# PSUM bank layout and semaphore waits of the GRU mixing stage (layer 1 output, layer 2 projections)

A Trainium2 kernel in raw Bass, reviewed for correctness before it was run.

## The reference

~~~python
import numpy as np
import jax
import jax.numpy as jnp
def _softmax(x, axis=-1):
    return jax.nn.softmax(x, axis=axis)
def _gelu(x):
    return jax.nn.gelu(x, approximate=True)
def _silu(x):
    return jax.nn.silu(x)
def _sigmoid(x):
    return jax.nn.sigmoid(x)
def _layernorm(x, axis=-1, eps=1e-05):
    m = jnp.mean(x, axis=axis, keepdims=True)
    v = jnp.var(x, axis=axis, keepdims=True)
    return (x - m) / jnp.sqrt(v + eps)
def _scatter_add(tgt, idx, src, axis=0):
    return tgt.at[idx].add(src)
def _segment_sum(src, seg, n):
    return jax.ops.segment_sum(src, seg, n)
kernel_name = 'mk_gnn_preln_d4_gnn_r16_d17c29'
def setup_inputs(seed: int=0):
    np.random.seed(seed)
    _w = jnp.asarray
    def _rec_inputs():
        import jax
        import jax.numpy as jnp
        _gk = jax.random.key(seed)
        x = -0.0003713 + 1 * jax.random.normal(jax.random.fold_in(_gk, 1), (6250, 256), jnp.float32)
        _s = jax.random.randint(jax.random.fold_in(_gk, 2), (50000,), 0, 6250, jnp.int32)
        _d = jax.random.randint(jax.random.fold_in(_gk, 3), (50000,), 0, 6250, jnp.int32)
        _loop = jnp.arange(6250, dtype=jnp.int32)
        src = jnp.concatenate([_s, _d, _loop])
        dst = jnp.concatenate([_d, _s, _loop])
        _o = jnp.argsort(dst, stable=True)
        src = src[_o]
        dst = dst[_o]
        edge_type_8 = jax.random.randint(jax.random.fold_in(_gk, 13), (106250,), 0, 8, jnp.int32)
        return (x, src, dst, edge_type_8)
    x, src, dst, edge_type_8 = _rec_inputs()
    def _L0_gnn_setup():
        import jax, jax.numpy as jnp
        import numpy as np
        N_NODES = 3125
        N_EDGES = 50000
        DIM = 256
        HEADS = 8
        DIM_OUT = 32
        key = jax.random.key(seed)
        ks = jax.random.split(key, 9)
        s = 1.0 / np.sqrt(DIM)
        inner = HEADS * DIM_OUT
        return {'x': jax.random.normal(ks[0], (N_NODES, DIM), dtype=jnp.float32), 'Wq': jax.random.uniform(ks[1], (DIM, inner), jnp.float32, -s, s), 'bq': jax.random.uniform(ks[2], (inner,), jnp.float32, -s, s), 'Wk': jax.random.uniform(ks[3], (DIM, inner), jnp.float32, -s, s), 'bk': jax.random.uniform(ks[4], (inner,), jnp.float32, -s, s), 'Wv': jax.random.uniform(ks[5], (DIM, inner), jnp.float32, -s, s), 'bv': jax.random.uniform(ks[6], (inner,), jnp.float32, -s, s), 'src': jax.random.randint(ks[7], (N_EDGES,), 0, N_NODES), 'dst': jax.random.randint(ks[8], (N_EDGES,), 0, N_NODES)}
    _L0_gnn_all = _L0_gnn_setup()
    _L0_gnn_in = {k: v for k, v in _L0_gnn_all.items() if k in ('Wq', 'bq', 'Wk', 'bk', 'Wv', 'bv')}
    del _L0_gnn_all
    def _L1_gnn_setup():
        import jax, jax.numpy as jnp
        import numpy as np
        N = 3125
        DIM = 256
        E = 50000
        def _srgnn_conv(x, W, b, src, dst, num_nodes):
            xl = x @ W.T + b
            msgs = xl[src]
            agg = jax.ops.segment_sum(msgs, dst, num_segments=num_nodes)
            cnt = jax.ops.segment_sum(jnp.ones((src.shape[0],), x.dtype), dst, num_segments=num_nodes)
            return agg / jnp.maximum(cnt, 1.0)[:, None]
        key = jax.random.key(seed)
        ks = jax.random.split(key, 11)
        stdv = 1.0 / np.sqrt(DIM)
        u = lambda k, shape: jax.random.uniform(k, shape, jnp.float32, -stdv, stdv)
        hidden = jax.random.normal(ks[0], (N, DIM), jnp.float32)
        edge_index = jax.random.randint(ks[1], (2, E), 0, N, jnp.int64)
        return {'hidden': hidden, 'edge_index': edge_index, 'W_in': u(ks[2], (DIM, DIM)), 'b_in': u(ks[3], (DIM,)), 'W_out': u(ks[4], (DIM, DIM)), 'b_out': u(ks[5], (DIM,)), 'W_ih': u(ks[6], (3 * DIM, 2 * DIM)), 'b_ih': u(ks[7], (3 * DIM,)), 'W_hh': u(ks[8], (3 * DIM, DIM)), 'b_hh': u(ks[9], (3 * DIM,))}
    _L1_gnn_all = _L1_gnn_setup()
    _L1_gnn_in = {k: v for k, v in _L1_gnn_all.items() if k in ('W_in', 'b_in', 'W_out', 'b_out', 'W_ih', 'b_ih', 'W_hh', 'b_hh')}
    del _L1_gnn_all
    def _L2_gnn_setup():
        import jax, jax.numpy as jnp
        import numpy as np
        N = 3125
        E = 50000
        DIN = 256
        DOUT = 256
        R = 8
        key = jax.random.key(seed)
        k1, k2, k3, k4, k5, k6 = jax.random.split(key, 6)
        h = jax.random.normal(k1, (N, DIN), dtype=jnp.float32)
        weight = jax.random.normal(k2, (R, DIN, DOUT), dtype=jnp.float32) * (1.0 / np.sqrt(DIN))
        sl_w = jax.random.normal(k3, (DOUT, DIN), dtype=jnp.float32) * (1.0 / np.sqrt(DIN))
        sl_b = jax.random.normal(k4, (DOUT,), dtype=jnp.float32) * 0.01
        edge_index = jax.random.randint(k5, (2, E), 0, N, dtype=jnp.int32)
        edge_type = jax.random.randint(k6, (E,), 0, R, dtype=jnp.int32)
        return {'h': h, 'weight': weight, 'sl_w': sl_w, 'sl_b': sl_b, 'edge_index': edge_index, 'edge_type': edge_type, 'num_nodes': N}
    _L2_gnn_all = _L2_gnn_setup()
    _L2_gnn_in = {k: v for k, v in _L2_gnn_all.items() if k in ('weight', 'sl_w', 'sl_b')}
    del _L2_gnn_all
    def _L3_gnn_setup():
        import jax, jax.numpy as jnp
        import numpy as np
        N_NODES = 6250
        N_EDGES = 100000
        D_IN = 256
        HEADS = 8
        D_HEAD = 32
        NEG_SLOPE = 0.2
        BN_EPS = 1e-05
        key = jax.random.key(seed)
        ks = jax.random.split(key, 8)
        x = jax.random.normal(ks[0], (N_NODES, D_IN), dtype=jnp.float32)
        edge_index = jax.random.randint(ks[1], (2, N_EDGES), 0, N_NODES, dtype=jnp.int32)
        W = jax.random.normal(ks[2], (D_IN, HEADS * D_HEAD), dtype=jnp.float32) / np.sqrt(D_IN)
        att_src = jax.random.normal(ks[3], (HEADS, D_HEAD), dtype=jnp.float32) / np.sqrt(D_HEAD)
        att_dst = jax.random.normal(ks[4], (HEADS, D_HEAD), dtype=jnp.float32) / np.sqrt(D_HEAD)
        bias = jax.random.normal(ks[5], (HEADS * D_HEAD,), dtype=jnp.float32) * 0.01
        gamma = jnp.ones((HEADS * D_HEAD,), dtype=jnp.float32)
        beta = jnp.zeros((HEADS * D_HEAD,), dtype=jnp.float32)
        return {'x': x, 'edge_index': edge_index, 'W': W, 'att_src': att_src, 'att_dst': att_dst, 'bias': bias, 'gamma': gamma, 'beta': beta}
    _L3_gnn_all = _L3_gnn_setup()
    _L3_gnn_in = {k: v for k, v in _L3_gnn_all.items() if k in ('W', 'att_src', 'att_dst', 'bias', 'gamma', 'beta')}
    del _L3_gnn_all
    return {'x': x, 'src': src, 'dst': dst, 'edge_type_8': edge_type_8, 'L0_gnn_Wq': _L0_gnn_in['Wq'], 'L0_gnn_bq': _L0_gnn_in['bq'], 'L0_gnn_Wk': _L0_gnn_in['Wk'], 'L0_gnn_bk': _L0_gnn_in['bk'], 'L0_gnn_Wv': _L0_gnn_in['Wv'], 'L0_gnn_bv': _L0_gnn_in['bv'], 'L1_gnn_W_in': _L1_gnn_in['W_in'], 'L1_gnn_b_in': _L1_gnn_in['b_in'], 'L1_gnn_W_out': _L1_gnn_in['W_out'], 'L1_gnn_b_out': _L1_gnn_in['b_out'], 'L1_gnn_W_ih': _L1_gnn_in['W_ih'], 'L1_gnn_b_ih': _L1_gnn_in['b_ih'], 'L1_gnn_W_hh': _L1_gnn_in['W_hh'], 'L1_gnn_b_hh': _L1_gnn_in['b_hh'], 'L2_gnn_weight': _L2_gnn_in['weight'], 'L2_gnn_sl_w': _L2_gnn_in['sl_w'], 'L2_gnn_sl_b': _L2_gnn_in['sl_b'], 'L3_gnn_W': _L3_gnn_in['W'], 'L3_gnn_att_src': _L3_gnn_in['att_src'], 'L3_gnn_att_dst': _L3_gnn_in['att_dst'], 'L3_gnn_bias': _L3_gnn_in['bias'], 'L3_gnn_gamma': _L3_gnn_in['gamma'], 'L3_gnn_beta': _L3_gnn_in['beta']}
def reference(x, src, dst, edge_type_8, L0_gnn_Wq, L0_gnn_bq, L0_gnn_Wk, L0_gnn_bk, L0_gnn_Wv, L0_gnn_bv, L1_gnn_W_in, L1_gnn_b_in, L1_gnn_W_out, L1_gnn_b_out, L1_gnn_W_ih, L1_gnn_b_ih, L1_gnn_W_hh, L1_gnn_b_hh, L2_gnn_weight, L2_gnn_sl_w, L2_gnn_sl_b, L3_gnn_W, L3_gnn_att_src, L3_gnn_att_dst, L3_gnn_bias, L3_gnn_gamma, L3_gnn_beta):
    import jax
    import jax.numpy as jnp
    def _L0_gnn_ref(x, Wq, bq, Wk, bk, Wv, bv, src, dst):
        import jax, jax.numpy as jnp
        import numpy as np
        N_NODES = 3125
        N_EDGES = 50000
        DIM = 256
        HEADS = 8
        DIM_OUT = 32
        n = x.shape[0]
        q = (x @ Wq + bq).reshape(n, HEADS, DIM_OUT)
        k = (x @ Wk + bk).reshape(n, HEADS, DIM_OUT)
        v = (x @ Wv + bv).reshape(n, HEADS, DIM_OUT)
        scores = jnp.einsum('ehd,ehd->eh', q[src], k[dst]) / jnp.sqrt(jnp.asarray(DIM_OUT, dtype=x.dtype))
        m = jax.ops.segment_max(scores, dst, num_segments=n)
        m = jnp.where(jnp.isfinite(m), m, 0.0)
        e = jnp.exp(scores - m[dst])
        z = jax.ops.segment_sum(e, dst, num_segments=n)
        p = e / jnp.maximum(z[dst], 1e-16)
        out = jax.ops.segment_sum(v[src] * p[:, :, None], dst, num_segments=n)
        return out.reshape(n, HEADS * DIM_OUT)
    def _L1_gnn_ref(hidden, edge_index, W_in, b_in, W_out, b_out, W_ih, b_ih, W_hh, b_hh):
        import jax, jax.numpy as jnp
        import numpy as np
        N = 3125
        DIM = 256
        E = 50000
        def _srgnn_conv(x, W, b, src, dst, num_nodes):
            xl = x @ W.T + b
            msgs = xl[src]
            agg = jax.ops.segment_sum(msgs, dst, num_segments=num_nodes)
            cnt = jax.ops.segment_sum(jnp.ones((src.shape[0],), x.dtype), dst, num_segments=num_nodes)
            return agg / jnp.maximum(cnt, 1.0)[:, None]
        src, dst = (edge_index[0], edge_index[1])
        n = hidden.shape[0]
        input_in = _srgnn_conv(hidden, W_in, b_in, src, dst, n)
        input_out = _srgnn_conv(hidden, W_out, b_out, dst, src, n)
        inputs = jnp.concatenate([input_in, input_out], axis=-1)
        gi = inputs @ W_ih.T + b_ih
        gh = hidden @ W_hh.T + b_hh
        i_r, i_i, i_n = jnp.split(gi, 3, axis=-1)
        h_r, h_i, h_n = jnp.split(gh, 3, axis=-1)
        reset_gate = jax.nn.sigmoid(i_r + h_r)
        input_gate = jax.nn.sigmoid(i_i + h_i)
        new_gate = jnp.tanh(i_n + reset_gate * h_n)
        return (1.0 - input_gate) * hidden + input_gate * new_gate
    def _L2_gnn_ref(h, weight, sl_w, sl_b, edge_index, edge_type, num_nodes):
        import jax, jax.numpy as jnp
        import numpy as np
        N = 3125
        E = 50000
        DIN = 256
        DOUT = 256
        R = 8
        src, dst = (edge_index[0], edge_index[1])
        hW = jnp.einsum('nd,rde->rne', h, weight)
        msg = hW[edge_type, src]
        m = jax.ops.segment_sum(msg, dst, num_segments=num_nodes)
        deg = jax.ops.segment_sum(jnp.ones_like(dst, dtype=h.dtype), dst, num_segments=num_nodes)
        deg = jnp.maximum(deg, 1.0)[:, None]
        return h @ sl_w.T + sl_b + m / deg
    def _L3_gnn_ref(x, edge_index, W, att_src, att_dst, bias, gamma, beta):
        import jax, jax.numpy as jnp
        import numpy as np
        N_NODES = 6250
        N_EDGES = 100000
        D_IN = 256
        HEADS = 8
        D_HEAD = 32
        NEG_SLOPE = 0.2
        BN_EPS = 1e-05
        N = x.shape[0]
        H, D = att_src.shape
        xh = (x @ W).reshape(N, H, D)
        a_src = jnp.einsum('nhd,hd->nh', xh, att_src)
        a_dst = jnp.einsum('nhd,hd->nh', xh, att_dst)
        loops = jnp.arange(N, dtype=edge_index.dtype)
        src = jnp.concatenate([edge_index[0], loops])
        dst = jnp.concatenate([edge_index[1], loops])
        e = jax.nn.leaky_relu(a_src[src] + a_dst[dst], NEG_SLOPE)
        m = jax.ops.segment_max(e, dst, num_segments=N)
        e = jnp.exp(e - m[dst])
        denom = jax.ops.segment_sum(e, dst, num_segments=N)
        alpha = e / denom[dst]
        msg = xh[src] * alpha[:, :, None]
        out = jax.ops.segment_sum(msg, dst, num_segments=N).reshape(N, H * D) + bias
        mean = jnp.mean(out, axis=0)
        var = jnp.var(out, axis=0)
        out = (out - mean) * jax.lax.rsqrt(var + BN_EPS) * gamma + beta
        return out + x
    edge_index = jnp.stack([src, dst])
    h = jnp.maximum(_layernorm(x, axis=-1), 0.0)
    x = x + _L0_gnn_ref(h, L0_gnn_Wq, L0_gnn_bq, L0_gnn_Wk, L0_gnn_bk, L0_gnn_Wv, L0_gnn_bv, src, dst)
    h = jnp.maximum(_layernorm(x, axis=-1), 0.0)
    x = x + _L1_gnn_ref(h, edge_index, L1_gnn_W_in, L1_gnn_b_in, L1_gnn_W_out, L1_gnn_b_out, L1_gnn_W_ih, L1_gnn_b_ih, L1_gnn_W_hh, L1_gnn_b_hh)
    h = jnp.maximum(_layernorm(x, axis=-1), 0.0)
    x = x + _L2_gnn_ref(h, L2_gnn_weight, L2_gnn_sl_w, L2_gnn_sl_b, edge_index, edge_type_8, 6250)
    h = jnp.maximum(_layernorm(x, axis=-1), 0.0)
    x = x + _L3_gnn_ref(h, edge_index, L3_gnn_W, L3_gnn_att_src, L3_gnn_att_dst, L3_gnn_bias, L3_gnn_gamma, L3_gnn_beta)
    return x
_drawn_inputs = setup_inputs
def setup_inputs(seed=0):
    import zlib
    import numpy as np
    out = dict(_drawn_inputs(seed))
    spreads = {'L3_gnn_gamma': (1.0, 0.2), 'L3_gnn_beta': (0.0, 0.1)}
    factors = {'L0_gnn_Wq': 4.43,
     'L0_gnn_bq': 8.0,
     'L0_gnn_Wk': 4.563,
     'L0_gnn_bk': 8.0,
     'L1_gnn_b_in': 8.0,
     'L1_gnn_b_out': 7.361,
     'L1_gnn_b_ih': 4.593,
     'L1_gnn_b_hh': 6.729,
     'L2_gnn_sl_b': 8.0,
     'L3_gnn_bias': 8.0}
    for name, (base, spread) in spreads.items():
        noise = np.random.default_rng([zlib.crc32(name.encode()), seed]).standard_normal(out[name].shape)
        drawn = base * np.exp(spread * noise) if base else spread * noise
        out[name] = jnp.asarray(drawn.astype(out[name].dtype))
    for name, factor in factors.items():
        out[name] = (out[name] * factor).astype(out[name].dtype)
    return out
~~~

## The kernel before

This version failed with a data race:

~~~text
PsumBankConflict: PSUM bank conflict (core 0): DVE READ(psum) and the earlier PE WRITE(psum) both use PSUM bank 2, partitions 0-31, and nothing orders them: the earlier instruction is PE instruction #10202 and engine DVE is only synchronized with PE instructions through #10199. Two engines may not access one 2048-byte PSUM bank within the same 32-partition quadrant at the same time, reads included and whether or not their bytes overlap (here partitions 0-2 on PE and 0-127 on DVE): the bank is one single-ported RAM per partition and the hardware does not arbitrate. On trn2 the NEFF runs to completion and NRT reports TRAINIUM_NC_ERROR_TYPE_PSUM_COLLISION (NRT_EXEC_COMPLETED_WITH_ERR, code 1004), a colliding read can return corrupted data and a colliding Activation or DVE write is mostly dropped; measured for every pairing of a PE write, an Activation read or write and a DVE read or write in one block, clean across quadrants and across banks. Order the two with a semaphore wait, or put them on different banks. (neuron-cc's scheduler fences such pairs, in a pass concourse does not run; Tile serializes the accesses to each PSUM bank.)
Prior Instruction I-136964 :  PE Matmult out=[dt.float32@psum_set+1280:[[4096, 3], [1, 128]]] in=[dt.float32@ident_set:[[128, 128], [1, 128]], dt.float32@rows_set+7213:[[8320, 128], [1, 3]]] start_tensor_calc=True stop_tensor_calc=True tile_size=(128, 32) tile_position=(0, 0)  update:S[gt_ps]++1
[cut]
~~~

Parts that the change does not touch are left out, as marked.

~~~python
from contextlib import ExitStack
import numpy as np
import concourse.bass as bass
from concourse import mybir
F32, I32, U8, BF16 = mybir.dt.float32, mybir.dt.int32, mybir.dt.uint8, mybir.dt.bfloat16
ALU, ACT, AX = mybir.AluOpType, mybir.ActivationFunctionType, mybir.AxisListType
DVE = mybir.EngineType.DVE
PE = mybir.EngineType.PE
P = 128
N, D, HEADS, DH, RELS, EDGES = 6250, 256, 8, 32, 8, 106250
TILES = 50
NP = TILES * P
COLS = 16 * -(-EDGES // (16 * P))
SLOTS = 880
GROUP = 8
RING = 16
ITERS = SLOTS // RING
ACCW = D + HEADS
KHW = D + 1
ROW = 2 * D + HEADS
BIG = 2.0 ** 126
HW = DH + 1
MIDS = 4 * D
# ... lines 24 to 49 left out
def build(nc, ctx, a, out):
    def sb(name, shape, dt=F32):
        return ctx.enter_context(nc.sbuf_tensor(name, shape, dt))
    def sem(name):
        return ctx.enter_context(nc.semaphore(name))
    def dram(name, shape, dt=F32):
        return nc.dram_tensor(name, shape, dt).ap()
# ... lines 57 to 102 left out
    psum = ctx.enter_context(nc.psum_tensor("psum", [P, 8, 512], F32))
# ... lines 104 to 110 left out
    def now(i, p, n=2):
        return n * i + p + n + 1
    def prev(i, p, n=2):
        return n * i + p + 1
    progs = {k: [] for k in ("sync", "gpsimd", "vector", "scalar", "tensor")}
# ... lines 116 to 120 left out
    KEYS, EROWS = 1024, P * COLS // 1024
    FIRST_K, LAST_K = 10, 17
    TILE_BIT, NODE_BIT = 24, 16
# ... lines 124 to 130 left out
    MASKS = 4
    mask = [kh[0:EROWS, 8 * KEYS + k * KEYS // 2:8 * KEYS + (k + 1) * KEYS // 2].bitcast(BF16) for k in range(MASKS)]
    PROWS = P - EROWS
    PBLK = KEYS // P
# ... lines 135 to 144 left out
    PHASES = LAST_K - FIRST_K
# ... lines 146 to 149 left out
    CONSTS = 8
# ... lines 151 to 184 left out
    def merge(c, to, of, d, flip=False, hi=None):
        v = nc.vector
        lo, hi = blocks(of, d)[:, :, 0], blocks(of, d)[:, :, 1] if hi is None else hi
        to_lo, to_hi = blocks(to, d)[:, :, 0], blocks(to, d)[:, :, 1]
        c.step(v.tensor_tensor(to_lo, lo, hi[:, :, ::-1] if flip else hi, ALU.min))
        c.then(v.tensor_tensor(to_hi, hi, lo[:, :, ::-1] if flip else lo, ALU.max))
    def ps_cols(half):
# ... lines 192 to 194 left out
    def const_vector(dve):
# ... lines 196 to 210 left out
        c.step(v.tensor_copy(part_i, part_f))
        c.then(v.tensor_scalar(tile1_pad, tile1_pad, 63.0, None, ALU.min))
        c.step(v.tensor_copy(tile1_pad_i, tile1_pad))
        for m in range(PHASES):
# ... lines 215 to 265 left out
    SORTED = (sum(range(1, FIRST_K + 1)) + sum(range(FIRST_K + 1, LAST_K + 1)) + PHASES) % 2
# ... lines 267 to 290 left out
    GROUPS = SLOTS // GROUP
# ... lines 292 to 316 left out
    def reload_vector(dve):
# ... lines 318 to 333 left out
        c.step(v.tensor_copy(dl[:, :], local_i))
        c.step(v.tensor_scalar(tile_i, tile1_s[64:65, :], -1.0, float(TILES - 1), ALU.add, ALU.min))
        c.step(v.memset(new_tile[:, 0:1], 1))
        c.step(v.tensor_tensor(new_tile[:, 1:], tile1_s[:, 1:], tile1_s[:, 0:SLOTS - 1], ALU.not_equal))
# ... lines 338 to 348 left out
    TI = TILES // 2
# ... lines 350 to 362 left out
    var_ready, std_ready, norm_ready = sem("var_ready"), sem("std_ready"), sem("norm_ready")
    turn_ps, ht_ready, proj_ps = sem("turn_ps"), sem("ht_ready"), sem("proj_ps")
    act_evac, dve_evac = sem("act_evac"), sem("dve_evac")
    a_ready, b_ready = sem("a_ready"), sem("b_ready")
# ... lines 367 to 380 left out
    def stream(sp, lo, table, outputs, used):
        def load(i, p):
            sp.wait_ge(used, prev(i, p))
            sp.dma_start(xb[p], tile_rows(table, 2 * (i - lo) + p)).then_inc(x_in[p], 16)
        def step(i, p, more):
# ... lines 386 to 413 left out
    def turned_relu(act, ip, p):
        act.wait_ge(turn_ps, now(ip, p))
        nc.scalar.activation(ht[p], psum[:, p, 0:D], ACT.Relu).then_inc(ht_ready, 1)
    def project(to, p, w, width, at, size, bias=None):
        for k in range(2):
# ... lines 419 to 432 left out
    def l0_sync(sp):
# ... lines 434 to 442 left out
        def load(i, p):
            sp.wait_ge(b_ready, prev(i, p))
            sp.dma_start(xb[p], tile_rows(a["x"], 2 * i + p)).then_inc(x_in[p], 16)
        stored = 0
# ... lines 447 to 504 left out
    def l0_tensor(pe):
        def step(i, p, ni, np_):
            pe.wait_ge(ht_ready, now(i, p))
            pe.wait_ge(a_ready, prev(i, p))
            project(psum[:, 2 + p, :], p, wts, W0, 0, 2 * D, brow[:, 0:2 * D]).then_inc(qv_ps, 1)
            if ni is not None:
                turn(pe, ni, np_)
            pe.wait_ge(dve_evac, prev(i, p))
            project(psum[:, 4 + p, 0:D], p, wts, W0, 2 * D, D, brow[:, 2 * D:3 * D]).then_inc(proj_ps, 1)
        pe.wait_ge(weights_sem, 32)
        turn(pe, 0, 0)
        tile_loop(pe, 0, step)
    HOTS = 6
# ... lines 518 to 523 left out
    def gather(pool, j, b, table, width, index):
        pool.wait_ge(agg_done, prev(j, b, RING))
        nc.gpsimd.indirect_dma_start(rows[:, b, 0:width], None, table,
                                     bass.IndirectOffsetOnAxis(index, 0)).then_inc(ring[b], 16)
# ... lines 528 to 532 left out
    def one_hots(dve, j, s0, h, to=oh, local=dl):
        if to is oh:
            dve.wait_ge(agg_done, prev(j, h * GROUP + GROUP - 1, RING))
        nc.vector.tensor_tensor(
            to[:, h], iota_row[:, :].unsqueeze(1).to_broadcast([P, GROUP, P]),
# ... lines 538 to 564 left out
    GH = GROUP * HEADS
    score = att_place(GH)
    shift = att_place(GH)
    BESTW, TOPW = GROUP * (HEADS + 1), 9 * HEADS
# ... lines 569 to 616 left out
    def attention(k, ka, dot, table, width, vat):
# ... lines 618 to 748 left out
        def keep_turned(act, j, h):
            i = j - shift_j
            act.wait_ge(oht_ps, now(i, h))
            act.wait_ge(max_ps, prev(i, h))
            if dot:
                act.wait_ge(key_ps, prev(i, 4 * h + 3, 8))
                nc.scalar.copy(oht[:, h].rearrange("p g e -> p (g e)"), ps_turn).then_inc(oht_sb, 1)
            nc.scalar.copy(oht16[:, h].rearrange("p g e -> p (g e)"), ps_turn).then_inc(oht16_sb, 1)
        def source_scores(act, j, h):
            act.wait_ge(shifted, prev(j - shift_j, h))
            for b in range(GROUP):
                act.wait_ge(ring[h * GROUP + b], landed(j))
            ends = rows[:, h * GROUP:(h + 1) * GROUP, vat:vat + ACCW].rearrange("p s (h d) -> p s h d", d=HW)
            nc.scalar.copy(score[h].rearrange("p (h s) -> p s h", s=GROUP), ends[:, :, :, DH]).then_inc(score_ready, 1)
        def widen(act, j, h):
            act.wait_ge(hot_in[h], 16 * (j - shift_j + 1))
            act.wait_ge(agg_done, prev(j, h * GROUP + GROUP - 1, RING))
            nc.scalar.copy(oh[:, h].rearrange("p g e -> p (g e)"),
                           oh16[:, h].rearrange("p g e -> p (g e)")).then_inc(wide_ready, 1)
        def marks_of(act, j, h):
            i = j - shift_j
            act.wait_ge(scan_ready, prev(i, h))
            nc.scalar.mul(seg[h], starts[:, bass.ds(2 * (j - lo) + h, 1), :].rearrange("p a e -> p (a e)"),
                          -BIG)
            act.wait_ge(best_ps, prev(i, h))
            nc.scalar.mul(best[h][:, GH:], last[:, bass.ds(slot(j, h), GROUP)], BIG).then_inc(seg_ready, 1)
            act.wait_ge(max_ready, prev(i, h))
            nc.scalar.mul(h9(mark[h][:, 0:9 * HEADS])[:, :, 1:9],
                          new_tile[:, bass.ds(slot(j, h), GROUP)].unsqueeze(1).to_broadcast([P, HEADS, GROUP]),
                          -BIG).then_inc(mark_ready, 1)
        def carry_top(act, j, h):
            act.wait_ge(fall_ready, prev(j - shift_j, h))
            act.wait_ge(max_ready, now(j - shift_j, h - 1))
            nc.scalar.copy(h9(found[h])[:, :, 0], h9(top[1 - h])[:, :, 8]).then_inc(carried, 1)
        def fetch_halves(act, j, h):
            act.wait_ge(shifted, prev(j - shift_j, h))
            tiles = slot_tiles(mybir.EngineType.Activation, slot(j, h), GROUP)
            for s in range(GROUP):
# ... lines 787 to 1142 left out
    def sort_by_source(dve, c):
# ... lines 1144 to 1230 left out
        c.step(v.tensor_copy(out_dl, local_i))
        c.then(v.tensor_scalar(out_tile_i, tile1_s[64:65, :], -1.0, float(TILES - 1), ALU.add, ALU.min))
        yield None
        for k in range(5):
# ... lines 1235 to 1249 left out
    EACH = SLOTS // TILES
# ... lines 1251 to 1277 left out
    def l1_gpsimd(pool):
        pool.wait_ge(ones_set, 1)
        for n in range(2 * SLOTS):
            s = n % SLOTS
            if n == SLOTS:
                pool.wait_ge(by_source, 1)
            index = src_i if n < SLOTS else out_src_i
            gather(pool, K1 + n // RING, n % RING, h1_tab, D, index[:, s:s + 1])
    def l1_vector(dve):
        v, c = nc.vector, v_own.bind(dve)
        def halve(t, phase):
            if t >= TILES:
                return
            p, total = t % 2, acc3[:, t:t + 1, 0:KHW].rearrange("p a f -> p (a f)")
            if phase == 0:
                if t >= 2:
                    dve.wait_ge(half_ps, t - 1)
                c.step(v.tensor_scalar_min(marks6[:, p, 3:6], total[:, D:].to_broadcast([P, 3]), 1.0))
                c.step(v.tensor_scalar_max(g_max[:, p:p + 1], total[:, D:], 1.0))
            if phase == 1:
                c.wait()
                c.step(v.reciprocal(rdeg[:, t:t + 1], g_max[:, p:p + 1]))
            if phase == 2:
                c.wait()
                v.tensor_scalar(g_gin[:, p], total[:, 0:D], rdeg[:, t:t + 1], None, ALU.mult).then_inc(half_ready, 1)
        v.memset(rows[:, :, D:KHW], 1.0).then_inc(ones_set, 1)
        c.step(v.memset(marks6, 1.0))
        one_hots(dve, K1, 0, 0)
        one_hots(dve, K1, 0, 1)
        c.then(v.memset(acc[:, :], 0.0))
        sorting = sort_by_source(dve, c)
        for n in range(2 * SLOTS):
            j, b, s = K1 + n // RING, n % RING, n % SLOTS
            if b == 0:
                tiles = slot_tiles(DVE, s, RING, tile_i if n < SLOTS else out_tile_i)
            accumulate(dve, j, b, tiles[b], KHW, sums=acc3 if n < SLOTS else kh3)
            after = n + GROUP
            if n % GROUP == 2 and n > GROUP and after < 2 * SLOTS:
                one_hots(dve, K1 + after // RING, after % SLOTS // RING * RING, after % RING // GROUP,
                         local=dl if after < SLOTS else out_dl)
            if n % 2 and n < SLOTS:
                due[n] = next(sorting, None)
            if n >= SLOTS:
                halve(*divmod(n - SLOTS, EACH))
        assert next(sorting, "end") == "end"
        dve.wait_ge(acc_done, now(K1 + 2 * ITERS - 1, RING - 1, RING))
    def l1_scalar(act):
        for m in range(PHASES):
            for half, d in enumerate((1 << m, KEYS // 2)):
                act.wait_ge(cols_turned, 2 * PHASES + 2 * m + half + 1)
                nc.scalar.copy(upper(half, d), blocks(ps_cols(half), d)[:, :, 1]).then_inc(upper_kept, 1)
        for k in range(TILES):
            p = k % 2
            act.wait_ge(half_ps, k + 1)
            nc.scalar.copy(g_turned[p], psum[:, 0, :].rearrange("p (c f) -> p c f", f=D))
            nc.scalar.copy(marks_row[p], psum[0:6, 1, 0:P]).then_inc(half_sb, 1)
            act.wait_ge(part_ps, k + 1)
            if k >= 2:
                act.wait_ge(part_out[p], 16 * (k // 2))
            nc.scalar.copy(g_part[p][:, 0:2], psum[:, 2, :].rearrange("p (c f) -> p c f", f=D))
            nc.scalar.copy(g_part[p][:, 2:4], psum[:, 3, :].rearrange("p (c f) -> p c f", f=D)).then_inc(part_sb, 1)
    def l1_tensor(pe):
        t = nc.tensor
        def gates_of(k, phase):
            p = k % 2
            turned = [g_turned[p][:, b // 2, b % 2 * P:(b % 2 + 1) * P] for b in range(4)]
            weight = [folded[:, 0], folded[:, 1], w_hh[:, 0], w_hh[:, 1]]
            if phase == 4:
                pe.wait_ge(half_ready, k + 1)
                pe.wait_ge(h_in[p], 16 * (k // 2 + 1))
                pe.wait_ge(half_sb, k)
                for b in range(2):
                    t.transpose(psum[:, 0, b * P:(b + 1) * P], g_gin[:, p, b * P:(b + 1) * P], ident[:, :])
            elif phase == 5:
                for b in range(2):
                    t.transpose(psum[:, 0, D + b * P:D + (b + 1) * P], g_h[:, p, b * P:(b + 1) * P], ident[:, :])
                t.matmul(psum[0:6, 1, 0:P], marks6[:, p], ident[:, :], start=True, stop=True).then_inc(half_ps, 1)
            elif 8 <= phase < 12:
                if phase == 8:
                    pe.wait_ge(half_sb, k + 1)
                    pe.wait_ge(part_sb, k)
                b = phase - 8
                t.matmul(psum[:, 2, :], turned[b], weight[b][:, 0:2 * D], start=b == 0, stop=False)
            elif phase == 12:
                t.matmul(psum[:, 2, :], marks_row[p], gb_in[:, 0:2 * D], start=False, stop=True)
                t.matmul(psum[:, 3, 0:D], turned[0], weight[0][:, 2 * D:], start=True, stop=False)
            elif phase == 13:
                t.matmul(psum[:, 3, 0:D], turned[1], weight[1][:, 2 * D:], start=False, stop=False)
                t.matmul(psum[:, 3, 0:D], marks_row[p], gb_in[:, 2 * D:3 * D], start=False, stop=True)
            elif phase == 14:
                t.matmul(psum[:, 3, D:], turned[2], weight[2][:, 2 * D:], start=True, stop=False)
                t.matmul(psum[:, 3, D:], turned[3], weight[3][:, 2 * D:], start=False, stop=False)
                t.matmul(psum[:, 3, D:], marks_row[p], gb_in[:, 3 * D:], start=False, stop=True).then_inc(part_ps, 1)
            else:
                return False
            return True
        def count(n):
            pe.wait_ge(mask_ready, TILES - 1 + n + 1)
            for b in range(PBLK):
                mm = t.matmul(psum[:, 4, n:n + 1], mask[n % MASKS][:, b * P:(b + 1) * P], one_b[0:EROWS],
                              start=b == 0, stop=b == PBLK - 1)
            mm.then_inc(mask_used, 1)
        def count_pads():
            pe.wait_ge(cnt_ready, 2)
            by_row = tcount.rearrange("p (r b) -> p r b", b=PBLK)
            for b in range(PBLK):
                mm = t.matmul(psum[0:PROWS, 4, 64 + b:64 + b + 1], by_row[:, :, b], ones[:, 0:1], start=True, stop=True)
            mm.then_inc(pads_ps, 1)
        def turn_keys(n, at):
            pe.wait_ge(cols_ready, 2 * PHASES + n + 1)
            for b in range(PBLK):
                mm = t.transpose(ps_cols(n % 2)[:, b * P:(b + 1) * P], keys[at][:, b * P:(b + 1) * P], ident[:, :])
            mm.then_inc(cols_turned, 1)
        def turn_slots():
            pe.wait_ge(cols_ready, 4 * PHASES + 1)
            for s in range(GROUP):
                mm = t.transpose(psum[:, s // 4, (s % 4) * P:(s % 4 + 1) * P], sorted_f[:, s * P:(s + 1) * P], ident[:, :])
            mm.then_inc(slots_turned, 1)
        pe.wait_ge(ones_set, 1)
        for n in range(2 * SLOTS):
            j, b = K1 + n // RING, n % RING
            if n % GROUP == 0:
                pe.wait_ge(oh_ready, 2 * (j - K1) + b // GROUP + 1)
            pe.wait_ge(ring[b], landed(j))
            aggregate(pe, j, b, 0, KHW)
            if n < SLOTS or (n - SLOTS) // EACH >= TILES or not gates_of(*divmod(n - SLOTS, EACH)):
                keep_warm(psum[:, 5, :], 1)
            what, at = due.get(n - 1) or (None, None)
            if what == "count":
                count(at)
            if what == "pads":
                count_pads()
            if what == "turn":
                turn_keys(*at)
            if what == "slots":
                turn_slots()
    stage_of(sync=l1_sync, gpsimd=l1_gpsimd, vector=l1_vector, scalar=l1_scalar, tensor=l1_tensor)
    place[0] = common_end
    gx = xb
    gh, gpart, gout, gturned, gpre, gnew, gcand = (carve(n) for n in (D, 4 * D, D, D, 2 * D, D, D))
    cmax, cinv, marks3 = (carve(n) for n in (1, 1, 3))
    marks3_row = [m[0:3] for m in marks_row]
    CHUNKS = [(0, 512), (512, 512), (1024, 512), (1536, 512), (2048, 256)]
    ON_ACT = 3
    g_in, old_in = ([sem(f"{n}{p}") for p in range(2)] for n in ("g_in", "old_in"))
    pre_ready, base_ready, gt_ps, gt_sb, gate_ps = (
        sem(n) for n in ("pre_ready", "base_ready", "gt_ps", "gt_sb", "gate_ps"))
    gate_sum, new_sum, gate_sb, new_ready, cand_ready, step_ready = (
        sem(n) for n in ("gate_sum", "new_sum", "gate_sb", "new_ready", "cand_ready", "step_ready"))
    x2_ready, xs_ready, chunk_ps, chunk_act = (sem(n) for n in ("x2_ready", "xs_ready", "chunk_ps", "chunk_act"))
    ps_out, ps_norm, ps_gate = psum[:, 0, 0:D], psum[:, 0, D:], psum[:, 1, :]
    ps_new, ps_marks = psum[:, 2, 0:D], psum[0:3, 2, D:D + P]
    def at_tile(t, stages=2):
        return stages * TI + t // 2, t % 2
    def mix_sync(sp):
        def load(t):
            i, p = at_tile(t)
            if t >= 2:
                sp.wait_ge(step_ready, t - 1)
            sp.dma_start(gpart[p], tile_rows(part_tab, t)).then_inc(g_in[p], 16)
            sp.dma_start(gh[p], tile_rows(h1_tab, t)).then_inc(old_in[p], 16)
            if t >= 2:
                sp.wait_ge(xs_ready, t - 1)
                sp.wait_ge(norm_ready, prev(i, p))
            sp.dma_start(gx[p], tile_rows(x1_tab, t)).then_inc(x_in[p], 16)
        load(0)
        load(1)
        for t in range(TILES):
            i, p = at_tile(t)
            if t + 2 < TILES:
                load(t + 2)
            sp.wait_ge(chunk_act, ON_ACT * (t + 1))
            sp.wait_ge(a_ready, now(i, p))
            sp.dma_start(hw_tab[t * P * RELS:(t + 1) * P * RELS, :].rearrange("(n r) f -> n (r f)", r=RELS),
                         hwb[p]).then_inc(out_a[p], 16)
            sp.wait_ge(b_ready, now(i, p))
            sp.dma_start(tile_rows(xs_tab, t), xsb[p]).then_inc(out_b[p], 16)
        for p in range(2):
            sp.wait_ge(out_a[p], 16 * (3 * TI + 1))
            sp.wait_ge(out_b[p], 16 * (2 * TI + 1))
    def mix_gpsimd(pool):
        g = nc.gpsimd
        def base(t):
            i, p = at_tile(t)
            pool.wait_ge(old_in[p], 16 * (t // 2 + 1))
            pool.wait_ge(x_in[p], 16 * (i + 2))
            g.tensor_tensor(gx[p], gx[p], gh[p], ALU.add).then_inc(base_ready, 1)
        pool.wait_ge(weights_sem, 32 + 32)
        base(0)
        for t in range(TILES):
            i, p = at_tile(t)
            if t + 1 < TILES:
                base(t + 1)
            pool.wait_ge(base_ready, t + 1)
            pool.wait_ge(step_ready, t + 1)
            g.tensor_tensor(gx[p], gx[p], gcand[p], ALU.add).then_inc(x2_ready, 1)
            pool.wait_ge(x2_ready, t + 1)
            pool.wait_ge(out_b[p], 16 * (i - TI + 1))
            g.tensor_tensor(xsb[p], gx[p], b2_rows, ALU.add).then_inc(xs_ready, 1)
    def mix_vector(dve):
        v, c = nc.vector, v_own.bind(dve)
        def prepare(t):
            p, other = t % 2, kh3[:, t:t + 1, :].rearrange("p a f -> p (a f)")
            if t >= 2:
                dve.wait_ge(gt_ps, t - 1)
            c.step(v.tensor_scalar_min(marks3[p], other[:, D:KHW].to_broadcast([P, 3]), 1.0))
            c.then(v.tensor_scalar_max(cmax[p], other[:, D:KHW], 1.0))
            c.then(v.reciprocal(cinv[p], cmax[p]))
            v.tensor_scalar(gout[p], other[:, 0:D], cinv[p], None, ALU.mult).then_inc(pre_ready, 1)
        def unit(t):
            i, p = at_tile(t)
            dve.wait_ge(gate_ps, 2 * t + 1)
            dve.wait_ge(g_in[p], 16 * (t // 2 + 1))
            v.tensor_tensor(gpre[p], ps_gate, gpart[p][:, 0:2 * D], ALU.add).then_inc(gate_sum, 1)
            dve.wait_ge(gate_ps, 2 * t + 2)
            v.tensor_tensor(gnew[p], ps_new, gpart[p][:, 2 * D:3 * D], ALU.add).then_inc(new_sum, 1)
            if t + 2 < TILES:
                prepare(t + 2)
            dve.wait_ge(gate_sb, t + 1)
            c.then(v.tensor_tensor(gcand[p], gpre[p][:, 0:D], gpart[p][:, 3 * D:], ALU.mult))
            dve.wait_ge(new_sum, t + 1)
            v.tensor_tensor(gnew[p], gnew[p], gcand[p], ALU.add).then_inc(new_ready, 1)
            dve.wait_ge(cand_ready, t + 1)
            dve.wait_ge(old_in[p], 16 * (t // 2 + 1))
            c.then(v.tensor_tensor(gcand[p], gcand[p], gh[p], ALU.subtract))
            v.tensor_tensor(gcand[p], gcand[p], gpre[p][:, D:], ALU.mult).then_inc(step_ready, 1)
            dve.wait_ge(x2_ready, t + 1)
            stats_of(dve, c, i, p, gx)
            normalise(dve, c, i, p, gx)
        prepare(0)
        prepare(1)
        unit(0)
        for t in range(TILES):
            i, p = at_tile(t)
            if t + 1 < TILES:
                unit(t + 1)
            dve.wait_ge(chunk_ps, 5 * t + 4)
            dve.wait_ge(out_a[p], 16 * (i + 1))
            v.tensor_copy(hwb[p][:, 1536:2048], psum[:, 6, :]).then_inc(a_ready, 1)
            dve.wait_ge(chunk_ps, 5 * t + 5)
            dve.wait_ge(xs_ready, t + 1)
            v.tensor_tensor(xsb[p], psum[:, 7, 0:D], xsb[p], ALU.add).then_inc(b_ready, 1)
    def mix_scalar(act):
        s = nc.scalar
        def turned(t):
            p = t % 2
            act.wait_ge(gt_ps, t + 1)
            if t >= 2:
                act.wait_ge(gate_ps, 2 * t - 2)
            s.copy(gturned[p], ps_out)
            s.copy(marks3_row[p], ps_marks).then_inc(gt_sb, 1)
        def gate(t):
            p = t % 2
            act.wait_ge(gate_sum, t + 1)
            s.activation(gpre[p], gpre[p], ACT.Sigmoid).then_inc(gate_sb, 1)
            if t + 1 < TILES:
                turned(t + 1)
            act.wait_ge(new_ready, t + 1)
            s.activation(gcand[p], gnew[p], ACT.Tanh).then_inc(cand_ready, 1)
        turned(0)
        gate(0)
        root(act, *at_tile(0))
        for t in range(TILES):
            i, p = at_tile(t)
            act.wait_ge(turn_ps, now(i - TI, p))
            s.activation(ht[p], ps_norm, ACT.Relu).then_inc(ht_ready, 1)
            if t + 1 < TILES:
                gate(t + 1)
            act.wait_ge(out_a[p], 16 * (i + 1))
            for k, (at, size) in enumerate(CHUNKS[:ON_ACT]):
                if k == 2 and t + 1 < TILES:
                    root(act, *at_tile(t + 1))
                act.wait_ge(chunk_ps, 5 * t + k + 1)
                s.copy(hwb[p][:, at:at + size], psum[:, 3 + k, :]).then_inc(chunk_act, 1)
    def mix_tensor(pe):
        t_ = nc.tensor
        def turn_out(t):
            p = t % 2
            pe.wait_ge(pre_ready, t + 1)
            if t >= 1:
                pe.wait_ge(gt_sb, t)
            for k in range(2):
                t_.transpose(ps_out[:, k * P:(k + 1) * P], gout[p][:, k * P:(k + 1) * P], ident[:, :])
            t_.matmul(ps_marks, marks3[p], ident[:, :], start=True, stop=True).then_inc(gt_ps, 1)
        def gates(t, to, at, size, freed):
            p = t % 2
            pe.wait_ge(gt_sb, t + 1)
            if t >= 1:
                pe.wait_ge(freed, t)
            for k in range(2):
                t_.matmul(to, gturned[p][:, k * P:(k + 1) * P], folded[:, 2 + k, at:at + size],
                          start=k == 0, stop=False)
            t_.matmul(to, marks3_row[p], gb_out[:, at:at + size], start=False, stop=True).then_inc(gate_ps, 1)
        def turn_norm(t):
            i, p = at_tile(t)
            pe.wait_ge(norm_ready, now(i, p))
            pe.wait_ge(ht_ready, prev(i - TI, p) + 1)
            for k in range(2):
                mm = t_.transpose(ps_norm[:, k * P:(k + 1) * P], nb[p][:, k * P:(k + 1) * P], ident[:, :])
            mm.then_inc(turn_ps, 1)
        turn_out(0)
        gates(0, ps_gate, 0, 2 * D, gate_sum)
        gates(0, ps_new, 2 * D, D, new_sum)
        turn_out(1)
        pe.wait_ge(weights_sem, 32 + 32)
        for t in range(TILES):
            i, p = at_tile(t)
            if t + 1 < TILES:
                gates(t + 1, ps_gate, 0, 2 * D, gate_sum)
            turn_norm(t)
            if t + 1 < TILES:
                gates(t + 1, ps_new, 2 * D, D, new_sum)
            if t + 2 < TILES:
                turn_out(t + 2)
            pe.wait_ge(ht_ready, now(i - TI, p))
            for k, (at, size) in enumerate(CHUNKS):
                if t >= 1:
                    if k < ON_ACT:
                        pe.wait_ge(chunk_act, ON_ACT * (t - 1) + k + 1)
                    elif k == ON_ACT:
                        pe.wait_ge(a_ready, now(*at_tile(t - 1)))
                    else:
                        pe.wait_ge(b_ready, now(*at_tile(t - 1)))
                project(psum[:, 3 + k, 0:size], p, w2_rows, W2, at, size).then_inc(chunk_ps, 1)
    stage_of(sync=mix_sync, gpsimd=mix_gpsimd, vector=mix_vector, scalar=mix_scalar, tensor=mix_tensor)
    K2 = 3 * ITERS
    def l2_sync(sp):
        load_weights(sp, (wts[:, 0:2 * D].rearrange("p (k n) -> p k n", k=2), kmajor(a["w3"], 2)))
        sp.dma_start(bcast, a["rows3"].to_broadcast([P, 5 * D])).then_inc(att_in, 16)
    def l2_gpsimd(pool):
        for n in range(SLOTS):
            gather(pool, K2 + n // RING, n % RING, hw_tab, D, rel_i[:, n:n + 1])
    def l2_vector(dve):
        c = v_own.bind(dve)
        one_hots(dve, K2, 0, 0)
        one_hots(dve, K2, 0, 1)
        c.then(nc.vector.memset(acc[:, :], 0.0))
        for n in range(SLOTS):
            j, b = K2 + n // RING, n % RING
            if b == 0:
                tiles = slot_tiles(DVE, n)
            accumulate(dve, j, b, tiles[b], D)
            after = n + GROUP
            if n % GROUP == 2 and n > GROUP and after < SLOTS:
                one_hots(dve, K2 + after // RING, after // RING * RING, after % RING // GROUP)
        dve.wait_ge(acc_done, now(K2 + ITERS - 1, RING - 1, RING))
    def l2_tensor(pe):
        for n in range(SLOTS):
            j, b = K2 + n // RING, n % RING
            if n % GROUP == 0:
                pe.wait_ge(oh_ready, 2 * (j - K1) + b // GROUP + 1)
            pe.wait_ge(ring[b], landed(j))
            aggregate(pe, j, b, 0, D)
            keep_warm(psum[:, 0, :], 1)
    stage_of(sync=l2_sync, gpsimd=l2_gpsimd, vector=l2_vector, tensor=l2_tensor)
    place[0] = common_end
    x3b, xr = carve(D), carve(ACCW)
    prod, aself, aleak = carve(2 * D), carve(HEADS), carve(HEADS)
    x_used = sem("x_used")
    att_src, att_dst = bcast[:, 0:D], bcast[:, D:2 * D]
    def l3_sync(sp):
        def outputs(i, p):
            t = 2 * (i - 3 * TI) + p
            sp.wait_ge(a_ready, now(i, p))
            sp.dma_start(tile_rows(x3_tab, t), x3b[p]).then_inc(out_b[p], 16)
            sp.wait_ge(b_ready, now(i, p))
            sp.dma_start(tile_rows(xh_tab, t), xr[p]).then_inc(out_a[p], 16)
        stream(sp, 3 * TI, xs_tab, outputs, a_ready)
        for p in range(2):
            sp.wait_ge(out_a[p], 16 * (4 * TI + 1))
            sp.wait_ge(out_b[p], 16 * (3 * TI + 1))
    def l3_vector(dve):
        v, c = nc.vector, v_own.bind(dve)
        def prepare(i, p):
            t = 2 * (i - 3 * TI) + p
            dve.wait_ge(x_in[p], 16 * (i + 2))
            dve.wait_ge(out_b[p], 16 * (i - TI + 1))
            v.scalar_tensor_tensor(x3b[p], acc3[:, bass.ds(t, 1), 0:D].rearrange("p a f -> p (a f)"),
                                   rdeg[:, bass.ds(t, 1)], xb[p], ALU.mult, ALU.add).then_inc(x_used, 1)
            dve.wait_ge(x_used, 2 * (i - 3 * TI) + p + 1)
            stats_of(dve, c, i, p, x3b)
            normalise(dve, c, i, p, x3b)
            dve.wait_ge(norm_ready, now(i, p))
            v.scalar_tensor_tensor(x3b[p], nb[p], 0.0, x3b[p], ALU.max, ALU.add).then_inc(a_ready, 1)
        def step(i, p, ni, np_):
            t = 2 * (i - 3 * TI) + p
            if ni is not None:
                prepare(ni, np_)
            dve.wait_ge(act_evac, now(i - 3 * TI, p))
            c.step(v.tensor_tensor(by_head(prod[p][:, 0:D]), heads_of(xr[p]), by_head(att_src), ALU.mult))
            n = c.step(v.tensor_tensor(by_head(prod[p][:, D:]), heads_of(xr[p]), by_head(att_dst), ALU.mult))
            c.wait(n - 1)
            c.step(v.tensor_reduce(ends_of(xr[p]), prod[p][:, 0:D].rearrange("p (h d) -> p h d", h=HEADS),
                                   axis=AX.X, op=ALU.add))
            tgt = adst3[:, bass.ds(t, 1), :].rearrange("p a f -> p (a f)")
            c.wait(n)
            c.then(v.tensor_reduce(tgt, prod[p][:, D:].rearrange("p (h d) -> p h d", h=HEADS),
                                   axis=AX.X, op=ALU.add))
            c.then(v.tensor_tensor(aself[p], ends_of(xr[p]), tgt, ALU.add))
            c.then(v.scalar_tensor_tensor(own3[:, bass.ds(t, 1), :].rearrange("p a f -> p (a f)"),
                                          aself[p], 0.2, aself[p], ALU.mult, ALU.max))
            dve.sem_inc(b_ready, 1)
        dve.wait_ge(att_in, 16)
        c.then(v.memset(mnode[:, :], -BIG))
        prepare(3 * TI, 0)
        tile_loop(dve, 3 * TI, step, 2 * 9)
        parts = [kh[:, adst_at + k * TILES * HEADS:adst_at + (k + 1) * TILES * HEADS] for k in range(3)]
        c.then(split(c, v, parts, TILES * HEADS))
    def l3_scalar(act):
        def prepare(i, p):
            root(act, i, p)
            turned_relu(act, i - TI, p)
        def step(i, p, ni, np_):
            act.wait_ge(proj_ps, now(i - 2 * TI, p))
            act.wait_ge(out_a[p], 16 * (i + 1))
            nc.scalar.copy(heads_of(xr[p]), by_head(psum[:, 2 + p, 0:D])).then_inc(act_evac, 1)
            if ni is not None:
                prepare(ni, np_)
        prepare(3 * TI, 0)
        tile_loop(act, 3 * TI, step)
    def l3_tensor(pe):
        def step(i, p, ni, np_):
            pe.wait_ge(ht_ready, now(i - TI, p))
            pe.wait_ge(act_evac, prev(i - 3 * TI, p))
            project(psum[:, 2 + p, 0:D], p, wts, D, 0, D).then_inc(proj_ps, 1)
            if ni is not None:
                turn(pe, ni, np_)
        pe.wait_ge(weights_sem, 32 + 32 + 16)
        turn(pe, 3 * TI, 0)
        tile_loop(pe, 3 * TI, step)
    stage_of(sync=l3_sync, vector=l3_vector, scalar=l3_scalar, tensor=l3_tensor)
    attention(4, 1, False, xh_tab, ACCW, 0)
    bias_b, gamma_b, beta_b = bcast[:, 2 * D:3 * D], bcast[:, 3 * D:4 * D], bcast[:, 4 * D:5 * D]
    FULL, REST = N // P, N % P
    place[0] = 0
    sq, fx = carve(D), carve(D)
    fxh = carve(ACCW)
    by_edges, by_own, top_f = (kh[:, 4096 + k * TILES * HEADS:4096 + (k + 1) * TILES * HEADS] for k in range(3))
    def t8(ap):
        return ap.rearrange("p (t h) -> p t h", h=HEADS)
    xh_in, es_ready, wself_ready, own_added = [sem("xh_in0"), sem("xh_in1")], sem("es_ready"), sem("wself_ready"), sem("own_added")
    sum_b, mean_b, gain_b = (kh[:, k * D:(k + 1) * D] for k in range(3))
    row_ready, sq_used = sem("row_ready"), sem("sq_used")
    mean_ps, sq_ready, var_ps, var_sb, gain_ready = (
        sem(n) for n in ("mean_ps", "sq_ready", "var_ps", "var_sb", "gain_ready"))
    f_in, f_out = [sem("f_in0"), sem("f_in1")], [sem("f_out0"), sem("f_out1")]
    f_used, f_ready = sem("f_used"), sem("f_ready")
# ... lines 1725 to 1863 left out
    def start_scalar(act):
        give(act, 2, std_ready, ht_ready, act_evac, seg_ready, mark_ready, alpha_ready, weight_ready)
        give(act, 2, oht_sb, oht16_sb)
    def start_tensor(pe):
# ... lines 1868 to 1896 left out
UPTO = None
def kernel(**inputs):
# ... lines 1899 to 1921 left out
    args = {k[3:]: nc.dram_tensor(k, v.shape, mybir.dt.from_np(v.dtype), kind="ExternalInput").ap()
            for k, v in arrays.items()}
    out = nc.dram_tensor("out", (N, D), F32, kind="ExternalOutput").ap()
# ... lines 1925 to 1928 left out
~~~

## The change

The mixing stage runs PE, ScalarE and VectorE over 50 node tiles and must keep two engines out of one PSUM bank at the same time. The change gives bank 0 to the turned aggregate, its marks and the turned norm, which ScalarE evacuates, bank 1 to the gate sums and bank 2 to the new-gate sum, which VectorE reads. As the norm now shares columns with the turned aggregate, `turn_out` waits for the Relu that empties `ps_norm`, and `turn_norm` waits for the copies that empty `ps_out` and `ps_marks`.

~~~diff
--- before.py
+++ after.py
@@ -1424,10 +1424,10 @@
         sem(n) for n in ("pre_ready", "base_ready", "gt_ps", "gt_sb", "gate_ps"))
     gate_sum, new_sum, gate_sb, new_ready, cand_ready, step_ready = (
         sem(n) for n in ("gate_sum", "new_sum", "gate_sb", "new_ready", "cand_ready", "step_ready"))
     x2_ready, xs_ready, chunk_ps, chunk_act = (sem(n) for n in ("x2_ready", "xs_ready", "chunk_ps", "chunk_act"))
-    ps_out, ps_norm, ps_gate = psum[:, 0, 0:D], psum[:, 0, D:], psum[:, 1, :]
-    ps_new, ps_marks = psum[:, 2, 0:D], psum[0:3, 2, D:D + P]
+    ps_out, ps_marks, ps_norm = psum[:, 0, 0:D], psum[0:3, 0, D:D + P], psum[:, 0, 0:D]
+    ps_gate, ps_new = psum[:, 1, :], psum[:, 2, 0:D]
     def at_tile(t, stages=2):
         return stages * TI + t // 2, t % 2
     def mix_sync(sp):
         def load(t):
@@ -1555,8 +1555,11 @@
             p = t % 2
             pe.wait_ge(pre_ready, t + 1)
             if t >= 1:
                 pe.wait_ge(gt_sb, t)
+            if t >= 2:
+                i, q = at_tile(t - 2)
+                pe.wait_ge(ht_ready, now(i - TI, q))
             for k in range(2):
                 t_.transpose(ps_out[:, k * P:(k + 1) * P], gout[p][:, k * P:(k + 1) * P], ident[:, :])
             t_.matmul(ps_marks, marks3[p], ident[:, :], start=True, stop=True).then_inc(gt_ps, 1)
         def gates(t, to, at, size, freed):
@@ -1570,9 +1573,9 @@
             t_.matmul(to, marks3_row[p], gb_out[:, at:at + size], start=False, stop=True).then_inc(gate_ps, 1)
         def turn_norm(t):
             i, p = at_tile(t)
             pe.wait_ge(norm_ready, now(i, p))
-            pe.wait_ge(ht_ready, prev(i - TI, p) + 1)
+            pe.wait_ge(gt_sb, min(t + 2, TILES))
             for k in range(2):
                 mm = t_.transpose(ps_norm[:, k * P:(k + 1) * P], nb[p][:, k * P:(k + 1) * P], ident[:, :])
             mm.then_inc(turn_ps, 1)
         turn_out(0)
~~~

## The check

The check is the build for the chip, then a run in the instruction-level simulator with its race detector on. The run must end, and the outputs must be finite and agree with the reference within bounds. The ways it can end:

A. it passes
B. a data race: two accesses to the same memory (SBUF, PSUM or DRAM) that nothing orders, a PSUM bank conflict among them
C. a semaphore race: a wait that different increments can meet, or an increment or clear that is not ordered with a wait and can change what the wait sees
D. deadlock or hang: instructions wait on each other for ever, whether the build finds the cycle, the simulator stops, or the run times out
E. NaN or inf turns up in an output or on the way
F. wrong values: finite, but they differ from the reference by more than the check allows
G. a read of memory that was never written or still holds another tile's data, or an access out of bounds
H. the build refuses the kernel: no space, an operand or instruction that the hardware rules do not allow, or a check of the builder such as low-precision accumulation
I. the chip stops the program with an error

## The review, before the run

**Bank 0 (edited).** PE writes it in `turn_out` and `turn_norm`; only ScalarE reads it.
- PE's order on the bank is out(0), out(1), norm(0), out(2), norm(1), and so on.
- out(1) waits `gt_sb` >= 1.
- norm(t) waits `gt_sb` >= min(t+2, 50), so out(t+1) has been copied.
- out(t+2) waits `ht_ready` >= `now(i - TI, q)` = 53+t. The base is 52 (2 given plus 50 in layer 0), so this is the Relu of tile t.
- norm(49) follows norm(48), whose Relu PE awaited before `project`.
- The dropped `prev(i - TI, p) + 1` wait is covered by that same wait.
- `gt_sb` rides on the second ScalarE copy. Layer 1 uses the same form with `half_sb`, and the run got past it.

**Banks 1 and 2.** Each has one writer (PE) and one reader (DVE). The `gates` writes wait `gate_sum` >= t or `new_sum` >= t. DVE waits `gate_ps` >= 2t+1 and 2t+2, which match PE's issue order. The reported conflict was `turn_out(1)` marks against `unit(0)` reading `ps_new`; it is gone, because marks left bank 2. Projections use banks 3 to 7 only.

**Written bits.** The PSUM page of the Trainium skill says a starting matmul clears bits over its whole bank in the quadrants it writes. Bank 0 holds no open accumulation when `ps_marks` starts, so this is harmless.

**Deadlock.** `turn_out(t+2)` now needs Relu(t), whose own wait is for `turn_norm(t)`, issued earlier in the same trip. The new `gt_sb` wait equals the one in `gates(t+1, ...)`. No cycle.

**SBUF tiles in this stage.** The earlier run stopped in `unit(0)`, so most of this stage has not been checked.
- `gturned`, `marks3_row`: `gate_ps` >= 2t-2. Safe.
- `gout`, `marks3`: `gt_ps` >= t-1. Safe.
- `gpre`, `gnew`, `gcand`: closed through `gate_sb`, `cand_ready` and `x2_ready`.
- `gx`: its reload waits `xs_ready` and `norm_ready`. Safe.
- `xsb`, `hwb`: `out_b` and `out_a` counts agree with the stage-end waits.
- `gpart`: read by DVE only, all before `step_ready`. Safe.

**`gh`, least trusted.** It has two readers: DVE (`gcand[p], gh[p], ALU.subtract`) and Pool (`g.tensor_tensor(gx[p], gx[p], gh[p], ALU.add)` in `base`). The reload waits only `sp.wait_ge(step_ready, t - 1)`, and the `xs_ready` wait comes after the `gh` DMA.

`step_ready` of tile t is a DVE increment. For tile 0 it follows `gate_ps`, `gt_ps`, `gate_sb`, `new_sum`, `cand_ready`, `g_in` and `old_in`. None of these comes from Pool, and `base_ready` is awaited by Pool alone.

For tile 1 onwards Pool's program order closes the gap. `base(t)` is issued before `x2(t-1)` and `xs(t-1)`, and SP has waited `xs_ready` >= t in `load(t+1)` before it reaches `load(t+2)`.

For tile 0 nothing does. SP runs `load(0)`, `load(1)`, then `load(2)`, which waits `step_ready` >= 1 and overwrites `gh[0]`. It has awaited no increment of Pool's in this stage. `base(0)` reads `gh[0]` after its own waits on `weights_sem`, `old_in[0]` and `x_in[0]`, so a late weight or `gx` load could even delay it past the overwrite. In simulated time the read probably comes first, so the values would be right, but a detector that works by ordering should report a DMA write against an unordered Pool read. The edit does not touch this, and the earlier stop in `unit(0)` came before `load(2)` could be issued.

**Numerics and shapes.** h + i(n-h) matches the reference. `ps_marks` is written and read on partitions 0-2, 128 columns. No operand shape changes.

Chances: A 0.21, B 0.65, C 0.03, D 0.03, E 0.01, F 0.04, G 0.01, H 0.01, I 0.01.

Forecast: B

## The result

The version failed with a data race.

~~~text
RaceCondition: Single-core race (core 0)
WRITE(rows) without proper synchronization with prior op READ(rows) which is Pool instruction #2698, but this WRITE is only synchronized with Pool instructions through #2697. The current op is SDMA packets on HWDGE queue of SP (qSPDynamicHW) engines 0,1,2,3,4,5,6,7,8,9,10,11,12,13,14,15 (#597 on engine 0).
Prior Instruction I-13081 :  PL TensorTensor wait:S[x_in0]>=832 out=[dt.float32@rows_set:[[8320, 128], [1, 256]]] in=[dt.float32@rows_set:[[8320, 128], [1, 256]], dt.float32@rows_set+1574:[[8320, 128], [1, 256]]] op=AluOpType.add  update:S[base_ready]++1
Current Instruction I-1266 :  SP DMACopy out=[dt.float32@rows_set+1574:[[8320, 128], [1, 256]]] in=[dt.float32@h1_tab_set+65536:[[256, 128], [1, 256]]] queue=qSPDynamicHW mode=Copy oob_is_err=True cce_op=AluOpType.bypass single_packet=False ant_dge_precooked=True  update:S[old_in0]+=16
~~~

## The repair

A later version passed the same check. Against the failing version:

~~~diff
--- before.py
+++ after.py
@@ -1428,18 +1428,19 @@
     ps_out, ps_marks, ps_norm = psum[:, 0, 0:D], psum[0:3, 0, D:D + P], psum[:, 0, 0:D]
     ps_gate, ps_new = psum[:, 1, :], psum[:, 2, 0:D]
     def at_tile(t, stages=2):
         return stages * TI + t // 2, t % 2
     def mix_sync(sp):
         def load(t):
             i, p = at_tile(t)
             if t >= 2:
                 sp.wait_ge(step_ready, t - 1)
+                sp.wait_ge(base_ready, t - 1)
             sp.dma_start(gpart[p], tile_rows(part_tab, t)).then_inc(g_in[p], 16)
             sp.dma_start(gh[p], tile_rows(h1_tab, t)).then_inc(old_in[p], 16)
             if t >= 2:
                 sp.wait_ge(xs_ready, t - 1)
                 sp.wait_ge(norm_ready, prev(i, p))
             sp.dma_start(gx[p], tile_rows(x1_tab, t)).then_inc(x_in[p], 16)
         load(0)
         load(1)
         for t in range(TILES):
~~~

## Why

**The two instructions.** The prior one is a Pool `TensorTensor` that waits `S[x_in0]>=832`, adds into `rows_set` at offset 0 and updates `base_ready`. In `base(t)` that is `g.tensor_tensor(gx[p], gx[p], gh[p], ALU.add).then_inc(base_ready, 1)`, with the wait `16 * (i + 2)`. 832 / 16 = 52, so i = 50. `at_tile(t)` gives i = 50 + t // 2, and the semaphore belongs to p = 0, so this is `base(0)`.

The current one is an SP DMA from `h1_tab` at element 65536, which is row 256, the start of tile 2. It writes `rows_set+1574`, the second operand of the Pool add, and increments `old_in0`. That is the `gh` load of `load(2)`.

**Why nothing orders them.** `gh[0]` is read by two engines: Pool in `base(0)` and DVE in `c.then(v.tensor_tensor(gcand[p], gcand[p], gh[p], ALU.subtract))`. Before the overwrite, `load(2)` waits only `sp.wait_ge(step_ready, t - 1)`, that is, `step_ready` >= 1. DVE makes that increment for tile 0 after waits on `gate_ps`, `g_in`, `gt_ps` (in `prepare(2)`), `gate_sb`, `new_sum`, `cand_ready` and `old_in`. None of these is incremented by Pool. DVE's first wait on Pool in this stage, `dve.wait_ge(x2_ready, t + 1)`, stands after `step_ready`. SP's own wait on Pool, `sp.wait_ge(xs_ready, t - 1)`, stands after the `gh` DMA.

So SP may reach the DMA without knowing that `base(0)` is done. The tool says this as being synchronized through Pool #2697, one short of #2698.

Later tiles are covered by Pool's program order. `load(3)` overwrites `gh[1]`, but by then `load(2)` has waited `xs_ready` >= 1, and that add is issued after `base(1)`. The same step holds for each later t.

**The repair.** The one added line is `sp.wait_ge(base_ready, t - 1)`. `base(t - 2)` makes the increment that brings `base_ready` to t - 1, and it is the Pool reader of the slot that `load(t)` overwrites. For t = 2 the wait asks for 1, which is `base(0)`. This is a real order on the read's completion, so it cures the race. It adds no cycle that the printed code shows: `base(t - 2)` needs the `gh` and `gx` loads of `load(t - 2)`, which SP issued before `load(t)`, and weights whose loads stand in lines left out; the later run passed.

The wait also stands before the `gpart` DMA. That buffer does not need it, since only DVE reads `gpart`. For t >= 3 it states directly what Pool's order already gave.

**What the reviewed change did.** The new bank layout and its waits have nothing to do with this race; the `gh` lines are the same before and after. The older conflict fits `turn_out(1)`. If PE #10199 is the last matmul of `gates(0, ps_new, ...)`, the two transposes are #10200 and #10201 and the marks matmul is #10202. On that reading the stop came at the DVE read of `ps_new` in `unit(0)`, before `step_ready` could be incremented, so the `gh` DMA of `load(2)` was never issued. This run passed that read, and the version that passed keeps the new layout.

**Not settled.** The tool calls the Pool read the prior operation, so the data was probably right in this run, but no comparison of values is shown. How late `base(0)` can run depends on weight loads in lines left out.

## On a chip

It could do harm: the SP DMA may put tile 2 into `gh[0]` before Pool has added tile 0, which would give wrong values in `x` for tile 0, and no page shown names an error that would report it. `base(0)` also waits on `weights_sem` and `x_in[0]`, which the path to `step_ready` of tile 0 does not need at that point. This rests on the code and on the Trainium skill's architecture overview, which calls unsynchronised concurrent access to the same memory a real hazard; no chip run is shown.

## The review in hindsight

The review named the buffer, the two instructions and the trip. The deciding step was to list both readers of `gh` and to ask which of them the reload's wait covers: "None of these comes from Pool, and `base_ready` is awaited by Pool alone." It then separated tile 0 from the rest by the place of the `xs_ready` wait, after the `gh` DMA in `load(2)`.

It also looked beyond the edited lines. Because the earlier run had stopped in `unit(0)`, it treated the rest of the stage as unchecked, and the fault lay there. The message bears out the trip count: 832 gives `base(0)`, and element 65536 gives tile 2. The review shows no flaw that bears on the outcome.

## What to carry to other kernels

When a buffer is read by two engines, its reload must be ordered after the completion of each of the two reads; a semaphore from one reader says nothing of the other unless that reader had waited for it, directly or through other waits. Check the first reuse separately, because program order may cover every later trip and leave only that one open. When a run stopped at an early fault, treat all code past that point as unchecked, even where the fix does not touch it.
